# A change to a kernel

A Trainium2 kernel in raw Bass. Each change is traced through the code before it is run; then its result is given, and at the end why.

## The inputs

The reference program's inputs, by name, type and shape:

~~~text
x: float32 [4, 512, 256]
ctx_1024: float32 [4, 512, 256]
L0_attn_W_in: float32 [1024, 256]
L0_attn_conv_w: float32 [512, 4]
L0_attn_conv_b: float32 [512]
L0_attn_W_xproj: float32 [33, 512]
L0_attn_A_log: float32 [16]
L0_attn_D_param: float32 [512]
L0_attn_W_out: float32 [256, 512]
L0_xattn_ig_kernel: float32 [768, 4]
L0_xattn_ig_bias: float32 [4]
L0_xattn_fg_kernel: float32 [768, 4]
L0_xattn_fg_bias: float32 [4]
L0_xattn_outnorm_weight: float32 [4, 64]
L0_ffn_gate_w: float32 [256, 8]
L0_ffn_w1: float32 [8, 256, 1024]
L0_ffn_w2: float32 [8, 1024, 256]
L0_ffn_w3: float32 [8, 256, 1024]
~~~

## The kernel

This version passes the check below. Parts that the changes do not touch are left out, as marked.

~~~python
from contextlib import ExitStack
import concourse.bass as bass
from concourse import mybir
F32 = mybir.dt.float32
F32R = mybir.dt.float32r
BF16 = mybir.dt.bfloat16
I32 = mybir.dt.int32
ALU = mybir.AluOpType
ACT = mybir.ActivationFunctionType
AX_X = mybir.AxisListType.X
RMAX = bass.bass_isa.ReduceOp.max
P = 128
B, S, D = 4, 512, 256
T = B * S
NQ = S // P
NT = T // P
# ... lines 17 to 30 left out
REGION = T + P
ROW = D + 4
WCOLS = 2 * KD * F + (F // P) * D
SURE = 2 * T // P // 2
# ... lines 35 to 55 left out
def decoder_kernel(nc, x, xT, ctx, ctxT, w_inT, conv_w, conv_b, w_xT, a_log, d_param, w_outT, gate_k, gate_b,
                   outnorm, router_w, w_exp, out):
    slots = nc.dram_tensor("slots", [(E * REGION) + P, ROW], F32).ap()
    total = nc.dram_tensor("total", [T + P, D], F32).ap()
    yscan = nc.dram_tensor("scan_out", [P, B, NJ, S], F32).ap()
    coef = nc.dram_tensor("scan_coef", [S, 3 * B * NS], F32).ap()
    with ExitStack() as stack:
# ... lines 63 to 67 left out
        xcol = sb("xcol", KD * T)[:, :].rearrange("p (k t) -> p k t", k=KD)
        n1, n2, n3, n4 = KD * 2 * DI + 4 * 516 + 2 * S, NT * H * DV + KD * T, NJ * T, 3 * WCOLS
# ... lines 70 to 113 left out
        assert at[0] <= NT * H * DV + KD * T, at
        at = [0]
        vaug = carve(region2, at, (NT, H, DV))
        ctxc = carve(region2, at, (KD, T))
        at = [0]
        xc = carve(region3, at, (NJ, T))
# ... lines 120 to 126 left out
        tot_at = NJ * T - 2 * NQ * H * DV
# ... lines 128 to 130 left out
        zs = carve(region4, at, (NJ, T))
# ... lines 132 to 143 left out
        def wslot(off):
            return bigr[:, bass.ds(off, 2 * WCOLS)]
# ... lines 146 to 150 left out
        yout = carve(region1, at, (2, D))
# ... lines 152 to 157 left out
        assert at[0] <= NJ * T, at
# ... lines 159 to 242 left out
        assert at[0] <= KD * T
# ... lines 244 to 249 left out
        whole, leading, lead, lead128 = (sb(n, 1) for n in ("whole", "leading", "lead", "lead128"))
# ... lines 251 to 273 left out
        rid = sb("rid", 2, I32)
# ... lines 275 to 387 left out
        fb_dma, fb_step, fb_gate, fb_out = (sem(f"fallback_{n}") for n in ("dma", "step", "gate", "out"))
# ... lines 389 to 404 left out
        shift_done, fin_done, out_done = sem("shift_done"), sem("fin_done"), sem("out_done")
# ... lines 406 to 415 left out
        def bc(ap, axis, shape):
            return ap.unsqueeze(axis).to_broadcast(shape)
# ... lines 418 to 428 left out
        def _(sp):
# ... lines 430 to 454 left out
            sp.dma_start(total[T:T + P, :], padrow[:, 0:D]).then_inc(total_set, 16)
# ... lines 456 to 469 left out
            def residual(u):
                first, n = UNITS[u]
                sp.wait_ge(x2_done, u + 1)
                sp.dma_start(total[first * P:(first + n) * P, :].rearrange("(i p) d -> p i d", p=P),
                             xtok[:, first:first + n, 0:D]).then_inc(total_set, 16)
            sp.dma_start(wstage, w_exp[0]).then_inc(w_loaded, 16)
            for u in range(2):
                residual(u)
            sp.wait_ge(w_ready, 1)
            sp.dma_start(wstage, w_exp[1]).then_inc(w_loaded, 16)
            for u in range(2, len(UNITS)):
                residual(u)
            sp.wait_ge(scattered, 16 * 2 * EARLY)
            sp.dma_start(fxg, slots[0:P, :]).then_inc(first_loaded, 16)
            sp.wait_ge(scattered, 16 * 2 * LEAD)
            sp.dma_start(xg[:, 0], slots[P:2 * P, :]).then_inc(xg_loaded[0], 16)
            sp.wait_ge(tables_done, 1)
            npair = sp.value_load(tab_n[0:1, 0:1], min_val=SURE, max_val=NB // 2)
            slot = sp.value_load(tab_slot[0:1, 1:2], min_val=0, max_val=E * REGION)
            sp.wait_ge(last_scattered, 16 * 2 * (NT - LEAD))
            sp.dma_start(xg[:, 1], slots[bass.ds(slot, P), :]).then_inc(xg_loaded[1], 16)
            sp.wait_ge(events_done, 1)
            events = sp.value_load(tab_n[0:1, 2:3], min_val=2, max_val=E)
            def regroup(g, s):
                if not isinstance(g, int) or g >= 2:
                    sp.wait_ge(turned, 2 * g - 2)
                    sp.sem_inc(sp_gate, 1)
                sp.wait_ge(mid_done, 2 * g + 2)
                for c in range(NC):
                    sp.dma_start(hgrp[CH * c:CH * (c + 1), s].rearrange("p a q r -> p (a q r)"),
                                 hmid[:, s, c].rearrange("p q r -> p (q r)")).then_inc(grouped[s], 16)
            def expert_of(n):
                return sp.value_load(tab_ev[0:1, bass.ds(n, 1)], min_val=0, max_val=E - 1)
            def load_up(e, half):
                part = slice(half * UP_PART, (half + 1) * UP_PART)
                sp.dma_start(wstage[:, part], w_exp[bass.ds(e, 1)].squeeze(0)[:, part]).then_inc(w_up_loaded, 16)
            def load_down(e):
                sp.dma_start(wstage[:, ACT_PART:], w_exp[bass.ds(e, 1)].squeeze(0)[:, ACT_PART:]).then_inc(w_down_loaded, 16)
            def event_of(g):
                return sp.value_load(tab_event[0:1, bass.ds(g, 1)], min_val=1, max_val=E - 1)
            def load_ahead(g):
                begun = sp.value_load(tab_load[0:1, bass.ds(g, 1)], min_val=0, max_val=7)
                far = not isinstance(g, int) or g > 3
                with sp.If(begun > 0):
                    for n in range(2 if far else 1):
                        with sp.If((begun & (1 << n)) > 0):
                            event = event_of(g - (n + 1))
                            e = expert_of(event + 2)
                            sp.wait_ge(w_low_up, 2 * event + n)
                            load_up(e, n)
                    if far:
                        with sp.If((begun & 4) > 0):
                            event = event_of(g - 3)
                            e = expert_of(event + 2)
                            sp.wait_ge(w_ready, event + 2)
                            load_down(e)
            sp.wait_ge(y_sent[1], 16)
            regroup(0, 0)
            regroup(1, 1)
            with sp.If(events > 2):
                sp.wait_ge(w_ready, 2)
                e = expert_of(2)
                for half in range(2):
                    load_up(e, half)
            regroup(2, 0)
            with sp.If(events > 2):
                load_down(expert_of(2))
            load_ahead(2)
            def pair(p):
                regroup(2 * p - 1, 1)
                load_ahead(2 * p - 1)
                regroup(2 * p, 0)
                load_ahead(2 * p)
            all_pairs(sp, pair)
            for s in range(2):
                for landed, count in ((xg_loaded[s], 16 * npair + 16), (y_sent[s], 16 * npair + 16 * s)):
                    sp.wait_ge(landed, count)
                    sp.sem_inc(sp_gate, 1)
            def rows_of(t, u):
                first, n = ENDS[u]
                return t[first * P:(first + n) * P, :].rearrange("(i p) d -> p i d", p=P)
            for u, (first, n) in enumerate(ENDS):
                sp.dma_start(ya[:, first:first + n, :], rows_of(total, u)).then_inc(y_back[u], 16)
            for u, (first, n) in enumerate(ENDS):
                sp.wait_ge(fin_done, u + 1)
                sp.dma_start(rows_of(out, u), ya[:, first:first + n, :]).then_inc(out_done, 16)
            sp.wait_ge(out_done, 16 * len(ENDS))
        def scan_step_by_step(pool):
            n = [0]
            def link(ins):
                n[0] += 1
                ins.then_inc(fb_step, 1)
                pool.wait_ge(fb_step, n[0])
            dst = coef.rearrange("(q p) (w b n) -> w b p q n", p=P, w=3, b=B)
            for w, src in enumerate((abar[:, :, 0:NS], bbar, xdbl[:, :, NS:2 * NS])):
                for b in range(B):
                    pool.dma_start(dst[w, b], src.rearrange("p (q b) n -> p b q n", b=B)[:, b]).then_inc(fb_dma, 16)
            pool.wait_ge(fb_dma, 16 * 3 * B)
            for item in ("gcT", "lbT", "rbT", ("laT", 0), ("laT", 1), ("raT", 0), ("raT", 1)):
                wait_drained(pool, item)
            for q in range(NQ - 1):
                wait_filled(pool, ("S", q))
            for b in range(B):
                wait_filled(pool, ("M1", b))
                wait_filled(pool, ("M2", b))
            pool.wait_ge(hst_done, 1)
            link(pool.memset(fb_h, 0.0))
            per = 4
            base = n[0]
            ops = 9
            with pool.Fori(0, S // per) as it:
                pool.dma_start(fb_c, coef.rearrange("(c s) w -> c (s w)", s=per)[bass.ds(it, 1), :]
                               .squeeze(0).partition_broadcast(P)).then_inc(fb_dma, 16)
                pool.wait_ge(fb_dma, 16 * 3 * B + 16 * (it + 1))
                for s in range(per):
                    done = [it * (per * ops) + (base + s * ops)]
                    def step(ins):
                        done[0] = done[0] + 1
                        ins.then_inc(fb_step, 1)
                        pool.wait_ge(fb_step, done[0])
                    c = fb_c[:, s * 3 * B * NS:(s + 1) * 3 * B * NS].rearrange("p (w b n) -> p w b n", w=3, b=B)
                    full = [P, B, NJ, NS]
                    xs = xc.rearrange("p j (b t) -> p b j t", b=B)[:, :, :, bass.ds(it * per + s, 1)].to_broadcast(full)
                    step(pool.tensor_tensor(fb_h, fb_h, bc(c[:, 0], 2, full), ALU.mult))
                    step(pool.tensor_tensor(fb_t, xs, bc(c[:, 1], 2, full), ALU.mult))
                    step(pool.tensor_tensor(fb_h, fb_h, fb_t, ALU.add))
                    pool.sem_inc(fb_gate, 1)
                    step(pool.tensor_scalar(fb_h, fb_h, CLIP, -CLIP, ALU.min, ALU.max))
                    step(pool.tensor_tensor(fb_t, fb_h, bc(c[:, 2], 2, full), ALU.mult))
                    for w in (8, 4):
                        step(pool.tensor_tensor(fb_t[:, :, :, 0:w], fb_t[:, :, :, 0:w], fb_t[:, :, :, w:2 * w], ALU.add))
                    step(pool.tensor_tensor(fb_t[:, :, :, 0:2], fb_t[:, :, :, 0:2], fb_t[:, :, :, 2:4], ALU.add))
                    step(pool.tensor_tensor(fb_y[:, :, :, s:s + 1], fb_t[:, :, :, 0:1], fb_t[:, :, :, 1:2], ALU.add))
                pool.sem_inc(fb_gate, 1)
                pool.dma_start(yscan.rearrange("p b j t -> p (b j) t")[:, :, bass.ds(it * per, per)],
                               fb_y.rearrange("p b j t -> p (b j) t")).then_inc(fb_out, 16)
                pool.wait_ge(fb_out, 16 * (it + 1))
            pool.dma_start(yx[:, 0:B, :], yscan.rearrange("p b j t -> p b (j t)")).then_inc(fb_out, 16)
            pool.wait_ge(fb_out, 16 * (S // per + 1))
        @block.gpsimd
        def _(pool):
            count = [0]
            def link(ins):
                count[0] += 1
                ins.then_inc(pool_step, 1)
                pool.wait_ge(pool_step, count[0])
            def keep(ap, pattern, base, cm, op=ALU.is_ge, fill=0.0, out=None):
                link(pool.affine_select(out=out if out is not None else ap, in_=ap, pattern=pattern, compare_op=op,
                                        fill=fill, base=base, channel_multiplier=cm))
            link(pool.memset(ident[:, :], 0.0))
            keep(ident[:, :], [[-1, P]], 0, 1, ALU.not_equal, 1.0)
            link(pool.memset(wxT[:, :, NX:], 0.0))
            link(pool.tensor_tensor(twofold, ident[:, 0:NX], ident[:, P // 2:P // 2 + NX], ALU.add))
            link(pool.memset(ones[:, :], 1.0))
            keep(ones[:, :], [[1, P]], 0, -1, out=tri[:, :])
            keep(tri[:, :].rearrange("p (c t) -> p c t", t=CH), [[-CH, NC], [0, CH]], 0, 1,
                 out=tri32[:, :].rearrange("p (c t) -> p c t", t=CH))
            keep(ones[:, :], [[-1, P]], -1, 1, out=behind)
            keep(behind.rearrange("p (c t) -> p c t", t=CH), [[CH, NC], [0, CH]], CH - 1, -1,
                 out=rest[:, :].rearrange("p (c t) -> p c t", t=CH))
            for r in range(NC - 1):
                keep(tri[:, :], [[0, P]], -CH * (r + 1), 1, out=since[:, r * P:(r + 1) * P])
            keep(ones[:, 0:NC - 1], [[-CH, NC - 1]], 0, 1, out=mask_la[:, :])
            keep(mask_la[:, :], [[CH, NC - 1]], CH - 1, -1)
            keep(ones[:, 0:NC - 1], [[-CH, NC - 1]], -CH, 1, out=mask_ra[:, :])
            link(pool.memset(ones16[:, :], 1.0))
            keep(ones16[:, :], [[1, P]], 0, -1, ALU.is_gt, out=before16[:, :])
# ... lines 637 to 647 left out
            link(pool.iota(padrow[:, D:D + 1], [[0, 1]], base=T, channel_multiplier=1, allow_small_or_imprecise_dtypes=True))
# ... lines 649 to 695 left out
            def scatter(tiles, g):
# ... lines 697 to 701 left out
                for i in tiles:
                    for k in range(2):
                        pool.indirect_dma_start(
                            out=slots, out_offset=bass.IndirectOffsetOnAxis(ap=pos[:, k, i:i + 1], axis=0),
                            in_=xtok[:, i, :], in_offset=None).then_inc(scattered if i < LEAD else last_scattered, 16)
            def low_weights(first, n):
                for k in range(first, first + n):
                    part = slice(k * WPART, (k + 1) * WPART)
                    pool.tensor_tensor(lo_of(slot_at[0])[:, part], wstage[:, part], hi_of(slot_at[0]).bitcast(F32)[:, part],
                                       ALU.subtract).then_inc(w_lo, 1)
            pool.wait_ge(w_hi, 1)
            low_weights(0, WPARTS)
            pool.wait_ge(w_lo, WPARTS)
            pool.sem_inc(w_ready, 1)
            rsqrt(NQ * H)
            head_weights(0)
            rsqrt(NQ)
            rsqrt(NQ * H)
            head_weights(1)
            rsqrt(NQ)
            scatter(range(0, 2), 0)
            rsqrt(NQ * H)
            scatter(range(2, 3), 0)
            head_weights(2)
            scatter(range(3, 4), 0)
            rsqrt(NQ)
            scatter(range(NQ, NQ + 2), 1)
            late = UNITS[B - 1][1]
            rsqrt(late * H)
            rsqrt((NQ - late) * H, late * H)
            scatter(range(NQ + 2, 2 * NQ), 1)
            rsqrt(late)
            rsqrt(NQ - late, late)
            scatter(range(2 * NQ, 3 * NQ), 2)
            scatter(range(3 * NQ, NT), 3)
            pool.wait_ge(total_set, 16 * (1 + len(UNITS)))
            wait_drained(pool, "fy")
            pool.indirect_dma_start(out=total, out_offset=bass.IndirectOffsetOnAxis(ap=frid[:, 0:1], axis=0),
                                    in_=fyout, in_offset=None, compute_op=ALU.add).then_inc(y_sent[1], 16)
            pool.wait_ge(w_hi, 2)
            pool.wait_ge(events_done, 1)
            for n in range(LO_PARTS):
                part = slice(n * WCOLS // LO_PARTS, (n + 1) * WCOLS // LO_PARTS)
                pool.tensor_tensor(lo_of(slot_at[1])[:, part], wstage[:, part], hi_of(slot_at[1]).bitcast(F32)[:, part],
                                   ALU.subtract).then_inc(w_lo, 1)
            pool.wait_ge(w_lo, WPARTS + LO_PARTS)
            e = pool.value_load(tab_ev[0:1, 1:2], min_val=1, max_val=E - 1)
            with pool.If(e > 1):
                pool.dma_start(wstage, w_exp[bass.ds(e, 1)].squeeze(0)).then_inc(w_again, 16)
                pool.wait_ge(w_again, 16)
                pool.tensor_tensor(hi_of(slot_at[1]), wstage, bc(zero[:, 0], 1, [P, WCOLS]), ALU.add).then_inc(w_step, 1)
                pool.wait_ge(w_step, 1)
                pool.tensor_tensor(lo_of(slot_at[1]), wstage, hi_of(slot_at[1]).bitcast(F32), ALU.subtract).then_inc(w_step, 1)
                pool.wait_ge(w_step, 2)
            pool.sem_inc(w_low_up, 1)
            pool.sem_inc(w_ready, 1)
            def event_of(g):
                return pool.value_load(tab_event[0:1, bass.ds(g, 1)], min_val=1, max_val=E - 1)
            def next_off(g):
                return pool.value_load(tab_noff[0:1, bass.ds(g, 1)], min_val=0, max_val=max(slot_at))
            def low_up(g):
                event, off = event_of(g), next_off(g)
                pool.wait_ge(w_hi, event + 2)
                pool.sem_inc(pool_gate, 1)
                for half in range(2):
                    part = slice(half * UP_PART, (half + 1) * UP_PART)
                    pool.tensor_tensor(lo_of(off)[:, part], wstage[:, part], hi_of(off).bitcast(F32)[:, part],
                                       ALU.subtract).then_inc(w_low_up, 1)
            def split_down(g):
                event, off = event_of(g), next_off(g)
                pool.wait_ge(w_low_up, 2 * event + 1)
                pool.wait_ge(w_down_loaded, 16 * event)
                pool.wait_ge(down_done, 2 * g)
                pool.sem_inc(pool_gate, 1)
                pool.tensor_tensor(hi_of(off)[:, ACT_PART:], wstage[:, ACT_PART:], bc(zero[:, 0], 1, [P, WCOLS - ACT_PART]),
                                   ALU.add).then_inc(w_rest, 1)
                pool.wait_ge(w_rest, event)
                pool.sem_inc(pool_gate, 1)
                pool.tensor_tensor(lo_of(off)[:, ACT_PART:], wstage[:, ACT_PART:], hi_of(off).bitcast(F32)[:, ACT_PART:],
                                   ALU.subtract).then_inc(w_ready, 1)
            def send_block(g, s):
                pool.wait_ge(y_sent[1 - s], 8 * (g + s) if s else 8 * g + 16)
                pool.wait_ge(yout_done, g + 1)
# ... lines 785 to 790 stand in the diff
                for s in range(2):
                    g = 2 * p + s
                    if isinstance(g, int) and g == 0:
                        continue
                    if not isinstance(g, int) or g >= 2:
                        send_block(g - 2, s)
                        with pool.If(begins(g - 1)):
                            split_down(g - 1)
                    with pool.If(begins(g)):
                        low_up(g)
            pair(0)
            pair(1)
            all_pairs(pool, pair)
# ... lines 804 to 809 stand in the diff
        def _(act):
            def conv_in(n):
                j = n % NJ
                wait_filled(act, ("xp", n))
                if n == 0:
                    act.wait_ge(ld_taps, 16 * 2)
                if n >= CBUFS:
                    act.wait_ge(xc_done, n - CBUFS + 1)
                act.activation(cbuf[:, n % CBUFS], ps(("xp", n))[:, :], ACT.Identity, bias=convb[:, j:j + 1],
                               scale=convw[:, j, TAPS - 1:TAPS]).then_inc(tap_done, 1)
            def gate_in(n):
                b, j = divmod(n, NJ)
                wait_filled(act, ("z", n))
                drain(("z", n), act.activation(zs[:, j, b * S:(b + 1) * S], ps(("z", n))[:, :], ACT.Silu))
            def conv_out(n):
                b, j = divmod(n, NJ)
                act.wait_ge(conv_done, n + 1)
                act.activation(xc[:, j, b * S:(b + 1) * S], cbuf[:, n % CBUFS], ACT.Silu).then_inc(xc_done, 1)
            def input_sums(b):
                wait_filled(act, ("xdT", b))
                if b:
                    wait_filled(act, ("xd", b - 1))
                drain(("xdT", b), act.copy(xdT, ps(("xdT", b))[:, :]))
            def by_tokens(b):
                for q in range(NQ):
                    i = NQ * b + q
                    wait_filled(act, ("xt", i))
                    drain(("xt", i), act.copy(xct(b, q), ps(("xt", i))[:, :]))
            for n in range(B * NJ):
                if n % NJ == 2 and n > NJ:
                    input_sums(n // NJ - 1)
                    by_tokens(n // NJ - 1)
                conv_in(n)
                if n < GATES_LAST:
                    gate_in(n)
                if n:
                    conv_out(n - 1)
            for n in range(GATES_LAST, B * NJ):
                gate_in(n)
                if n == GATES_LAST + 1:
                    conv_out(B * NJ - 1)
            input_sums(B - 1)
            act.wait_ge(ld_small, 16 * 6)
            act.activation(aneg, alog[:, :], ACT.Exp).then_inc(exp_done, 1)
            act.wait_ge(vmin_done, 1)
            act.activation(expv, horner, ACT.Exp).then_inc(exp_done, 1)
            by_tokens(B - 1)
            act.wait_ge(dtA_done, 1)
            act.activation(abar[:, :, 0:NS], dtA[:, :, 0:NS], ACT.Exp).then_inc(exp_done, 1)
            def cum(item, h):
                return ps(item)[:, h * 256:(h + 1) * 256].rearrange("p (i n) -> p i n", n=NS)
            wait_filled(act, "cumB")
            act.activation(ediff[:, 0:2], ps("cumB")[:, :].rearrange("p (r i n) -> p r i n", r=2, n=NS),
                           ACT.Exp).then_inc(cumexp_done, 1)
            wait_filled(act, "cumC")
            act.activation(ediff[:, 2], cum("cumC", 0), ACT.Exp).then_inc(cumexp_done, 1)
            act.activation(wt[:, :, 0:NS], cum("cumC", 1), ACT.Exp).then_inc(cumexp_done, 1)
            wait_filled(act, "cumD")
            act.activation(la[:, :, 3 * NS:4 * NS], cum("cumD", 0), ACT.Exp).then_inc(cumexp_done, 1)
            drain("cumD", act.activation(dec, ps("cumD")[:, 256:256 + NQ], ACT.Exp))
            wait_filled(act, "cumA")
            act.activation(lb[:, :, 0:NS], cum("cumA", 0), ACT.Exp, scale=-1.0).then_inc(cumexp_done, 1)
            act.activation(rb[:, :, 0:NS], cum("cumA", 0), ACT.Exp).then_inc(cumexp_done, 1)
            act.activation(rc[:, :, 0:NS], cum("cumA", 1), ACT.Exp).then_inc(cumexp_done, 1)
            for item, dst in (("abT", hst[:, 0]), (("raT", 0), raT[:, 0]), (("raT", 1), raT[:, 1]), ("lbT", lbT), ("rbT", rbT),
                              ("gcT", gcT), (("laT", 0), laT[:, 0]), (("laT", 1), laT[:, 1])):
                wait_filled(act, item)
                src = ps(item)[:, :]
                drain(item, act.copy(dst, src if item == "abT" else src.rearrange("p (q t) -> p q t", t=P)))
            act.wait_ge(scan_checked, 1)
            clipped = act.value_load(bad[0:1, 0:1], min_val=0, max_val=1)
            with act.If(clipped < 1):
                for j in range(NJ):
                    for b in range(B):
                        wait_filled(act, ("y", b, j))
                        act.sem_inc(y_ready, 1)
            with act.If(clipped > 0):
                for j in range(NJ):
                    for b in range(B):
                        wait_filled(act, ("y", b, j))
# ... lines 890 to 999 left out
            def slot_of(g):
                return act.value_load(tab_slot[0:1, bass.ds(g, 1)], min_val=0, max_val=E * REGION)
            def load_rows(g, s):
# ... lines 1003 to 1006 left out
                act.dma_start(xg[:, s], slots[bass.ds(slot, P), :]).then_inc(xg_loaded[s], 16)
# ... lines 1008 to 1010 left out
            def high_turned(g, u):
                act.wait_ge(turned, 2 * g + (u + 1))
                if not isinstance(g, int) or g:
                    act.wait_ge(down_done, 2 * g + (u - 1))
                act.copy(hTh[:, u], bank[4 + u][:, :].rearrange("p (c t) -> p c t", t=P)).then_inc(hTh_done, 1)
            def high_up(g):
                with act.If(act.value_load(tab_first[0:1, bass.ds(g, 1)], min_val=0, max_val=1) > 0):
                    event = act.value_load(tab_event[0:1, bass.ds(g, 1)], min_val=1, max_val=E - 1)
                    off = act.value_load(tab_noff[0:1, bass.ds(g, 1)], min_val=0, max_val=max(slot_at))
# ... lines 1020 to 1023 left out
            def pair(p):
                for s in range(2):
                    g = 2 * p + s
                    silu(g, 0)
                    if isinstance(g, int) and g == 0:
# ... lines 1029 to 1059 left out
        def _(dve):
# ... lines 1061 to 1143 left out
                    ins = dve.tensor_copy(hst[:, 0], ps(("S", 0))[:, :])
                else:
                    ins = dve.scalar_tensor_tensor(hst[:, q], hst[:, q - 1], dec[:, q:q + 1], ps(("S", q))[:, :],
                                                   ALU.mult, ALU.add)
# ... lines 1148 to 1172 left out
            def ask(var, add, at=0):
                asked[0] += 1
                n = var.shape[1]
                if isinstance(add, float):
# ... lines 1177 to 1263 left out
            rend = ps("R")[:, :].rearrange("p (q b n) -> p q b n", q=NQ, b=B)
# ... lines 1265 to 1489 left out
            def row_meta(g, s):
# ... lines 1491 to 1498 left out
                chain(dve.tensor_scalar(first, xg[:, s, D + 1:D + 2], eblk[:, bass.ds(g, 1)], None, ALU.is_equal))
                if isinstance(g, int) and g == 0:
# ... lines 1501 to 1573 left out
            def keep_meta(g, s):
                dve.wait_ge(meta_done, g + 1)
                if not isinstance(g, int) or g >= 2:
# ... lines 1577 to 1585 left out
            def turn(g, s, u):
                if u == 0:
                    dve.wait_ge(grouped[s], 32 * (g - s) + 64)
                if not isinstance(g, int) or g:
# ... lines 1590 to 1596 left out
            def weigh(g, s, down_in=6):
                dve.wait_ge(meta_kept, g + 1)
                if not isinstance(g, int) or g >= 2:
                    dve.wait_ge(y_sent[s], 8 * (g - s) + 16 * s)
                dve.tensor_copy(rid[:, s:s + 1], kept[:, s, 0:1]).then_inc(rid_done, 1)
                dve.wait_ge(rid_done, g + 1)
                dve.wait_ge(down_done, 2 * g + 2)
                dve.tensor_scalar(yout[:, s], bank[down_in][:, 0:D], kept[:, s, 1:2], None, ALU.mult).then_inc(yout_done, 1)
            def pair(p):
                for s in range(2):
                    g = 2 * p + s
                    if isinstance(g, int) and g == 0:
# ... lines 1609 to 1622 left out
                    if not isinstance(g, int) or g >= 2:
# ... lines 1624 to 1644 left out
        def _(pe):
# ... lines 1646 to 1703 left out
            def total(item, h, left, last=False):
# ... lines 1705 to 1710 left out
            total("cumB", 0, since[:, 0:P])
            total("cumB", 1, since[:, P:2 * P], True)
            claim("cumC")
            total("cumC", 0, since[:, 2 * P:3 * P])
            total("cumC", 1, behind, True)
            claim("cumD")
            total("cumD", 0, rest[:, :])
# ... lines 1718 to 1723 left out
            total("cumA", 0, tri32[:, :])
            total("cumA", 1, tri[:, :], True)
# ... lines 1726 to 2008 left out
            def turn_rows(g, s):
                pe.wait_ge(xg_loaded[s], 8 * (g - s) + 16)
                if isinstance(g, int) and g == 0:
# ... lines 2012 to 2049 left out
            def up(g, s, u, off):
                pe.wait_ge(xgT_done, g + 1)
                if not isinstance(g, int) or g:
# ... lines 2053 to 2060 left out
            def down(g, u, off, high, low, into=6):
                pe.wait_ge(hTh_done, 2 * g + (u + 1))
                pe.wait_ge(hTl_done, 2 * g + (u + 1))
                if into == 6 and u == 0 and (not isinstance(g, int) or g):
# ... lines 2065 to 2076 left out
            def event_of(g):
                return pe.value_load(tab_event[0:1, bass.ds(g, 1)]) & (E - 1)
            def offset_of(event):
                return ((event & 1) * (slot_at[1] - slot_at[0]) + slot_at[0]).with_bounds(min_val=0, max_val=max(slot_at))
            def pair(p):
                for s in range(2):
                    g = 2 * p + s
                    if isinstance(g, int) and g == 0:
# ... lines 2085 to 2096 left out
                    if isinstance(g, int) and g == 1:
# ... lines 2098 to 2115 left out
def kernel(**inputs):
# ... lines 2117 to 2120 left out
    x, ctx = (a[k].reshape(T, D) for k in ("x", "ctx_1024"))
    w1, w3 = (a[k].reshape(E, KD, P, F).transpose(0, 2, 1, 3).reshape(E, P, KD * F) for k in ("L0_ffn_w1", "L0_ffn_w3"))
    w2 = a["L0_ffn_w2"].reshape(E, F // P, P, D).transpose(0, 2, 1, 3).reshape(E, P, (F // P) * D)
    laid = {
        "x": x, "xT": x.T, "ctx": ctx, "ctxT": ctx.T,
        "w_inT": a["L0_attn_W_in"].T, "conv_w": a["L0_attn_conv_w"], "conv_b": a["L0_attn_conv_b"].reshape(NJ, P).T,
        "w_xT": a["L0_attn_W_xproj"].T, "a_log": a["L0_attn_A_log"], "d_param": a["L0_attn_D_param"].reshape(NJ, P).T,
        "w_outT": a["L0_attn_W_out"].T,
        "gate_k": np.concatenate([a["L0_xattn_ig_kernel"], a["L0_xattn_fg_kernel"]], axis=1),
        "gate_b": np.concatenate([a["L0_xattn_ig_bias"], a["L0_xattn_fg_bias"]]),
        "outnorm": a["L0_xattn_outnorm_weight"].reshape(D), "router_w": a["L0_ffn_gate_w"],
        "w_exp": np.concatenate([w1, w3, w2], axis=2),
# ... lines 2133 to 2139 left out
    args.append(nc.dram_tensor("out", (T, D), F32, kind="ExternalOutput").ap())
# ... lines 2141 to 2143 left out
~~~

## The check

Each version is built for the chip and then run in the instruction-level simulator with its race detector on. The run must end, and the outputs must be finite and agree with the reference within bounds. A version can fail by a data race, a semaphore race, a deadlock, NaN or inf, wrong values, a read of memory that it has not written, or a refusal by the build. The simulator fills memory that was never written with NaN and refuses most reads of bytes that still belong to an earlier tile.

## Change 1, to the kernel above

~~~diff
--- before.py
+++ after.py
@@ -785,6 +785,7 @@
                 pool.sem_inc(pool_gate, 1)
                 pool.indirect_dma_start(out=total, out_offset=bass.IndirectOffsetOnAxis(ap=rid[:, s:s + 1], axis=0),
                                         in_=yout[:, s], in_offset=None, compute_op=ALU.add).then_inc(y_sent[s], 16)
+                if not isinstance(g, int) and False: pass
             def begins(g):
                 return pool.value_load(tab_first[0:1, bass.ds(g, 1)], min_val=0, max_val=1) > 0
             def pair(p):
@@ -804,6 +805,10 @@
             last = pool.value_load(tab_n[0:1, 1:2], min_val=2 * SURE - 2, max_val=NB - 2) + 1
             send_block(last - 1, 0)
             send_block(last, 1)
+            pool.indirect_dma_start(out=out, out_offset=bass.IndirectOffsetOnAxis(ap=rid[:, 0:1], axis=0),
+                                    in_=yout[:, 0], in_offset=None, bounds_check=T - 1, oob_is_err=False).then_inc(fb_out, 16)
+            pool.indirect_dma_start(out=yout[:, 0], out_offset=None, in_=total,
+                                    in_offset=bass.IndirectOffsetOnAxis(ap=rid[:, 0:1], axis=0)).then_inc(fb_out, 16)
             for first, n in ENDS:
                 rsqrt(n, first)
         @block.scalar
~~~

### Trace

1. Hunk one adds `if not isinstance(g, int) and False: pass` in `send_block`. Hunk two adds two indirect DMAs on the gpsimd queue after `send_block(last, 1)`. The first scatters `yout[:, 0]` to DRAM `out` at rows `rid[:, 0:1]` with `bounds_check=T - 1`. The second gathers rows of `total` at the same indices into `yout[:, 0]`. Each increments `fb_out` by 16.

2. Hunk one: the condition ends in `and False` and its body is `pass`. It emits no instruction, so no wait or count moves. Closed.

3. Names and shapes of hunk two. `out` is the argument of `decoder_kernel`, built as `(T, D)` F32. The `out=None` of `keep` is local to that function. `fb_out` is created with the `fallback_` semaphores. `yout` is carved `(2, D)`, so `yout[:, 0]` is 128 rows of D = 256 floats, matching rows of `out` and `total`. `rid` is an I32 tile of two columns. Source and destination are both F32, so no cast arises, and indirect DMA is issued from GpSimd, which is the legal queue for it. Nothing here calls for a refusal.

4. Could the new increments disturb a wait on `fb_out`? Its printed waits are in `scan_step_by_step`: `pool.wait_ge(fb_out, 16 * (it + 1))` and the final `16 * (S // per + 1)`. These belong to the scan fallback, which feeds `yx` before the expert blocks. The call site is left out, but the new increments come near the tail of the gpsimd program and no printed wait on `fb_out` follows them. No semaphore race is shown.

5. What is complete when the first new DMA issues? Take npair = 8, the smallest value if `SURE` = 2 * 16 // 2 // ... is evaluated: T = 2048, P = 128, so `2 * T // P // 2` = 16. The correction is SURE = 16, hence npair at least 16, last = 31 at the minimum. `send_block(30, 0)` waits `y_sent[1]` for 8 * 30 + 16 = 256 and `yout_done` for 31. `send_block(31, 1)` waits `y_sent[0]` for 8 * (31 + 1) = 256 and `yout_done` for 32. SP expects `y_sent[0]` to end at 16 * 16 + 16 * 0 less its own offset; the loop tuple gives `16 * npair + 16 * s`, so 256 for s = 0 and 272 for s = 1.

6. So `y_sent[0]` = 256 means block 30's accumulate has landed before block 31's accumulate issues. `yout[:, 0]` is written by VectorE (`yout_done`), and `rid[:, 0]` is written before it in `weigh`. The read side of the first scatter therefore has valid, ordered data. That suspicion closes on the two waits of `send_block(last, 1)`.

7. Does anything order the second new DMA's write of `yout[:, 0]` after the first one's read of it? They are adjacent, with no `pool.wait_ge(fb_out, ...)` between. Both sit on one queue, but the Trainium skill's DMA page says placing two DMAs on the same queue or engine does not substitute for a wait on the first one's completion semaphore, and nothing orders DMAs across the 16 engines. On different engines, the write to `yout[:, 0]` can overtake the read feeding `out`. Where a row's read and write fall on different engines, this is an unordered write after read in SBUF.

8. What of the gather's read of `total`? Block 31's accumulate, `in_=yout[:, s]` with `compute_op=ALU.add`, raises `y_sent[1]` from 256 to 272. The new gather issues without waiting for 272. It reads DRAM `total` while that accumulate may be writing it. Rows shared by block 30 and block 31 are possible, since each token goes to two experts, and the padding rows past T may be shared as well. This is a second unordered pair.

9. What of `out`? SP waits `y_sent[s]`, loads `ya` from `total`, waits `fin_done`, and issues `sp.dma_start(rows_of(out, u), ya...)`. Those stores cover all T rows over `ENDS`. No printed SP wait names `fb_out`, and pool goes straight on to `rsqrt(n, first)` without a completion wait. The new scatter's writes to rows of `out` and SP's writes to the same rows are unordered. If the scatter landed last, the final result would be replaced by one expert's contribution, but SP's stores normally come much later. Values may well survive in a given run.

10. Whether `ya` or other late tiles alias `yout` in region1 depends on lines left out, so nothing is claimed.

11. Weighing: the missing edges exist on every schedule. The `yout[:, 0]` pair, the read of `total` beside the accumulate and the double write of `out` each give the race detector unordered accesses. Wrong values are only possible and come later. No deadlock follows, since no wait was added. The forecast is a data race, first met at the two adjacent new DMAs or at the gather against block 31's accumulate.

Verdict before the run: it fails with a data race (chance of passing: 4 in 100).

### Result

The version failed with a data race.

~~~text
RaceCondition: Single-core race (core 0)
WRITE(out) without proper synchronization with prior op WRITE(out) that updates fallback_out to 16, but this WRITE only waited on fallback_out >= 0. Both are SDMA packets (numbered per (queue, engine) ring, over the whole run, in the order their producers registered them): prior is packet #69 on SWDGE queue 0 (qPoolDynamic) engine 0; current is packets on HWDGE queue of SP (qSPDynamicHW) engines 0,1,2,3,4,5,6,7,8,9,10,11,12,13,14,15 (#209 on engine 0): different DMA queues, and nothing but a waited semaphore orders packets across queues. Remedy: wait the earlier DMA's semaphore before issuing  [cut]
Prior Instruction I-2586 :  PL DMACopy out=[dt.float32@out_set:[[256, 2048], [1, 256]]] in=[dt.float32@region1_set+2568:[[5136, 128], [1, 256]], dt.int32@rid_set:[[2, 128], [1, 1]], R[Pool_val_2047_2584]] queue=qPoolDynamic mode=Copy oob_is_err=False cce_op=AluOpType.bypass single_packet=False ant_dge_precooked=False  update:S[fallback_out]+=16
Current Instruction I-1004 :  SP DMACopy wait:S[fin_done]>=3 out=[dt.float32@out_set+196608:[[256, 128], [32768, 4], [1, 256]]] in=[dt.float32@region2_set+1536:[[8256, 128], [256, 4], [1, 256]]] queue=qSPDynamicHW mode=Copy oob_is_err=True cce_op=AluOpType.bypass single_packet=False ant_dge_precooked=True  update:S[out_done]+=16
~~~

## Trying a fix

Step 9 found this pair: packet #69 of I-2586 is the Pool scatter to out raising fallback_out to 16; I-1004 is SP's store of out, waiting only on fin_done>=3. Steps 7 and 8 supply the pairs on yout and total, mended too.

~~~diff
--- before.py
+++ after.py
@@ -543,5 +543,5 @@
             all_pairs(sp, pair)
             for s in range(2):
-                for landed, count in ((xg_loaded[s], 16 * npair + 16), (y_sent[s], 16 * npair + 16 * s)):
+                for landed, count in ((xg_loaded[s], 16 * npair + 16), (y_sent[s], 16 * npair + 32 - 16 * s)):
                     sp.wait_ge(landed, count)
                     sp.sem_inc(sp_gate, 1)
@@ -807,7 +807,11 @@
             send_block(last, 1)
             pool.indirect_dma_start(out=out, out_offset=bass.IndirectOffsetOnAxis(ap=rid[:, 0:1], axis=0),
-                                    in_=yout[:, 0], in_offset=None, bounds_check=T - 1, oob_is_err=False).then_inc(fb_out, 16)
+                                    in_=yout[:, 0], in_offset=None, bounds_check=T - 1, oob_is_err=False).then_inc(y_sent[0], 16)
+            pool.wait_ge(y_sent[0], 8 * (last + 1) + 16)
+            pool.sem_inc(pool_gate, 1)
+            pool.wait_ge(y_sent[1], 8 * (last + 1) + 16)
+            pool.sem_inc(pool_gate, 1)
             pool.indirect_dma_start(out=yout[:, 0], out_offset=None, in_=total,
-                                    in_offset=bass.IndirectOffsetOnAxis(ap=rid[:, 0:1], axis=0)).then_inc(fb_out, 16)
+                                    in_offset=bass.IndirectOffsetOnAxis(ap=rid[:, 0:1], axis=0)).then_inc(y_sent[0], 16)
             for first, n in ENDS:
                 rsqrt(n, first)
~~~

With last + 1 = 2 * npair, y_sent[0] rises from 16 * npair by 16 per new DMA, whether or not the scan fallback raised fb_out. Pool waits for the scatter and the last accumulate before the gather; SP waits for 16 * npair + 32 before loading ya or storing out. Pool's waits need only its own DMAs, so no cycle forms. The remaining risk is a left-out use of y_sent or pool_gate; that is unlikely. Chance of passing: 86 in 100.

The patched version passed the check.

The run confirms that the reported pair is gone and that the check reports no other; the patched version was not run on a chip. The patch cures the fault. The need for the two Pool waits is argued from steps 7 and 8, not proven. SP's wait stands before the `ya` loads, although only its stores to `out` conflict with the scatter, so the overlap of those loads with both new DMAs is given up. No other printed place needs mending.

## Why change 1 failed

The two DMAs are on different queues, and, as the message puts it, nothing but a waited semaphore orders packets across queues; the Trainium skill's DMA page names the completion semaphore as the ordering a kernel author has. Before the change, SP's stores were the only printed writes of `out`, so its waits on `y_sent` had only the accumulates into `total` to cover. They did not cover the new scatter, which raised `fb_out`.

A chip is exposed too: a late scatter would replace final rows with one block's `yout`.

The trace in hindsight. Step 9 decided it. Step 11 ranks wrongly with "first met at the two adjacent new DMAs or at the gather against block 31's accumulate": the reported pair is step 9's. Its "each give the race detector unordered accesses" is not borne out for the pairs of steps 7 and 8, since the one report names neither.

Step 8's read of `total` beside an accumulate is unsafe by the rule that a DMA reading what an earlier one writes must wait for its semaphore. Step 7's overtaking depends on how the rows fall on engines: within one ring the later write comes after the earlier read, and across engines nothing orders them. The patched version orders both pairs.

Step 5's "npair = 8" is false but corrected there to 16. Its "less its own offset" takes nothing away: the offset is `16 * s` = 0 for s = 0, and before the change `y_sent[0]` ends at exactly 256 for npair = 16.

The message settles part of step 10: the store's source, `ya`, lies in region2, while `yout` lies in region1.

To carry over. When a DMA becomes a second writer of an output, check that the final store is ordered after that DMA's full completion count, by its own wait or through a chain of waits on other engines. Check also that no other DMA or earlier path can already have filled that count.
